# Image tower: patch convolution, attention and gated feed-forward over 64 images

A Trainium2 kernel in raw Bass, and a series of changes to it. Each change is traced through the code, then its result is given.

The kernel holds 3136 tokens of 64 images as columns over 128 partitions and works in eight groups of 392 columns. A first block does the patch convolution, its normalisation and a dense layer; a second does attention and routing; a third does the feed-forward in 32 chunks per group. In the third, the tensor engine's `up` fills one of four PSUM banks, the vector engine scales it twice, the scalar engine applies Gelu, and GpSimd adds the two halves into the eight-slot `hidden`. `down` then accumulates a group's 32 chunks in bank 6 or 7, with every fourth chunk multiplied in high and low parts, and `finish` adds bias and residual for the store. Each engine runs its own program, and within a block counting semaphores awaited with `wait_ge` order the handovers and the reuse of slots and banks.

## The inputs

The reference program's inputs, by name, type and shape:

~~~text
x: float32 [64, 112, 112, 3]
L0_tok_conv_w: float32 [16, 16, 15, 128]
L0_tok_conv_b: float32 [128]
L0_tok_gamma: float32 [128]
L0_tok_beta: float32 [128]
L0_tok_dense_w: float32 [128, 128]
L0_tok_dense_b: float32 [128]
L0_attn_gamma: float32 [128]
L0_attn_w_qkv: float32 [128, 1536]
L0_attn_w_out: float32 [512, 128]
L0_ffn_Wg: float32 [128, 8]
L0_ffn_W1: float32 [8, 128, 512]
L0_ffn_b1: float32 [8, 512]
L0_ffn_W2: float32 [8, 512, 128]
L0_ffn_b2: float32 [8, 128]
~~~

## The kernel

This version passes the check below. Parts that the changes do not touch are left out, as marked.

~~~python
from contextlib import ExitStack
import numpy as np
import concourse.bass as bass
from concourse import mybir
F32 = mybir.dt.float32
F32R = mybir.dt.float32r
F16 = mybir.dt.float16
ALU = mybir.AluOpType
ACT = mybir.ActivationFunctionType
AX_X = mybir.AxisListType.X
D = 128
N = 49
IMAGES = 64
GROUPS = 8
GI = IMAGES // GROUPS
T = GI * N
TOKENS = IMAGES * N
PATCH, SIDE, CH = 16, 7, 3
K_CONV = 960
KC = 8
KP = K_CONV // KC
PARTS = 4
PC = KC // PARTS
PAIRS = 4
HD = 64
QT = T // 4
EXPERTS, DFF = 8, 512
FC = EXPERTS * DFF // D
W1_PART = EXPERTS * DFF // GROUPS
TAB = 64
LOG_SCALE = 2.0 ** 20
RMS_FLOOR = (1e-8 ** 2 / D) * 1e-5
C_IDENT, C_CENTRE, C_HEADS, C_HEADROWS, C_NEGID, C_COS, C_SIN = 0, 128, 256, 384, 512, 561, 610
C_WIDTH = C_SIN + 49
V_CONVB, V_GAMMA, V_BETA, V_DENSEB, V_ATTNG, V_B1, V_B2 = 0, 1, 2, 3, 4, 5, 37
V_WIDTH = 45
def vit_tower(nc, patches, shifted_w, vectors, dense_w, w_qkv, w_out, w_gate, w1, w2, consts, out):
    with ExitStack() as ctx:
        def sem(name):
            return ctx.enter_context(nc.semaphore(name))
        def sb(name, shape, dt=F32, scope=ctx):
            return scope.enter_context(nc.sbuf_tensor(name, shape, dt))
        psum = ctx.enter_context(nc.psum_tensor("psum", [128, 8, 512], F32))
# ... lines 44 to 49 left out
        cols = sb("cols", [128, 4])
        eps_conv, eps_ln, ln_shift, b2_sum = (cols[:, i:i + 1] for i in range(4))
        residual = sb("residual", [128, TOKENS])
        normed = sb("normed", [128, TOKENS])
# ... lines 54 to 69 left out
        with ExitStack() as own:
            shifts = sb("shifts", [KP, PARTS, 5, KC * D // PARTS], F32, own)
            conv_w = sb("conv_w", [KP, KC, D], F32, own)
            conv_mean = sb("conv_mean", [KP, KC], F32, own)
            patch = sb("patch", [KP, KC, T], F32, own)
            dense_raw = sb("dense_raw", [128, D], F32, own)
            dense_g = sb("dense_g", [128, D], F32, own)
# ... lines 77 to 93 left out
            small_in = sem("small_in")
            shifts_in = [sem(f"shifts_in{c}") for c in range(PARTS)]
            qkv_in = sem("qkv_in")
            attn_in = sem("attn_in")
            ffn_in = sem("ffn_in")
            patch_in = [sem(f"patch_in{c}") for c in range(PARTS)]
            fills = sem("fills")
            fold = sem("fold")
# ... lines 102 to 110 left out
            swap_done = sem("swap_done")
            conv_done = sem("conv_done")
            y_out = sem("y_out")
            var1_done = sem("var1_done")
            log1_done = sem("log1_done")
            rstd1_done = sem("rstd1_done")
            y_normed_done = sem("y_normed_done")
            dense_done = sem("dense_done")
            square2_done = sem("square2_done")
            residual_done = sem("residual_done")
            var2_done = sem("var2_done")
            floored_done = sem("floored_done")
            log2_done = sem("log2_done")
            rstd2_done = sem("rstd2_done")
            normed_done = sem("normed_done")
            Y, VAR1, PLAIN, CENTRED, VAR2, BIAS = (psum[:, i, 0:T] for i in range(6))
            block = own.enter_context(nc.Block())
            @block.sync
            def _(sp):
                for c in range(PARTS):
                    sp.dma_start(shifts[:, c, :, :], shifted_w[:, c, :, :]).then_inc(shifts_in[c], 16)
                sp.dma_start(qkv_raw, w_qkv).then_inc(qkv_in, 16)
                def next_patches(g):
                    for c in range(PARTS):
                        sp.wait_ge(conv_done, (g - 1) * (PARTS) + c + 1)
                        sp.dma_start(patch[:, PC * c:PC * c + PC, :],
                                     patches[bass.ds(g, 1), :, PC * c:PC * c + PC, :].rearrange("a p c t -> p (a c) t")).then_inc(patch_in[c], 16)
                next_patches(1)
                sp.dma_start(w1_raw, w1).then_inc(ffn_in, 16)
                with sp.Fori(2, GROUPS) as g:
                    next_patches(g)
            @block.scalar
            def _(act):
                act.preload_act_table_set("natural_log_exp_and_others")
                for c in range(PARTS):
                    act.dma_start(patch[:, PC * c:PC * c + PC, :], patches[0, :, PC * c:PC * c + PC, :]).then_inc(patch_in[c], 16)
                act.dma_start(vec[:, :], vectors).then_inc(small_in, 16)
                act.dma_start(const[:, :], consts).then_inc(small_in, 16)
                act.dma_start(dense_raw[:, :], dense_w).then_inc(small_in, 16)
                act.dma_start(wo_sb[:, :, :], w_out).then_inc(attn_in, 16)
                act.dma_start(wg_sb[:, :], w_gate).then_inc(attn_in, 16)
                def leave_conv(g):
                    act.wait_ge(conv_done, (g + 1) * (PARTS))
                    if not (isinstance(g, int) and g == 0):
                        act.wait_ge(var1_done, g)
                    nc.scalar.activation(square[:, :], Y, ACT.Square, bias=conv_bc[:, 0:1]).then_inc(y_out, 1)
                    if not (isinstance(g, int) and g == 0):
                        act.wait_ge(y_normed_done, g)
                    nc.scalar.activation(y[:, :], Y, ACT.Identity, bias=conv_bc[:, 0:1]).then_inc(y_out, 1)
                def norm1(g):
                    act.wait_ge(var1_done, g + 1)
                    nc.scalar.activation(log1[:, :], VAR1, ACT.Ln, bias=eps_conv).then_inc(log1_done, 1)
                    act.wait_ge(log1_done, g + 1)
                    nc.scalar.activation(rstd1[:, :], log1[:, :], ACT.Exp, scale=-0.5).then_inc(rstd1_done, 1)
                def leave_dense(g):
                    act.wait_ge(dense_done, 2 * g + 1)
                    nc.scalar.activation(square2[:, :], CENTRED, ACT.Square, bias=dense_bc[:, 0:1]).then_inc(square2_done, 1)
                    act.wait_ge(dense_done, 2 * g + 2)
                    nc.scalar.activation(residual[:, bass.ds(g * T, T)], PLAIN, ACT.Identity, bias=dense_b[:, 0:1]).then_inc(residual_done, 1)
                def norm2(g):
                    act.wait_ge(floored_done, g + 1)
                    nc.scalar.activation(log2[:, :], floored[:, :], ACT.Ln, scale=LOG_SCALE).then_inc(log2_done, 1)
                    act.wait_ge(log2_done, g + 1)
                    if not (isinstance(g, int) and g == 0):
                        act.wait_ge(normed_done, g)
                    nc.scalar.activation(rstd2[:, :], log2[:, :], ACT.Exp, scale=-0.5, bias=ln_shift).then_inc(rstd2_done, 1)
                def split_w1(i):
                    here = bass.ds(i * W1_PART, W1_PART)
                    nc.scalar.activation(w1_hi[:, here], w1_raw[:, here], ACT.Copy).then_inc(w1_hi_done, 1)
                act.wait_ge(bias_ready, 3)
                leave_conv(0)
                norm1(0)
                act.wait_ge(qkv_steps, 1)
                nc.scalar.activation(wqk_hi[:, 0, :], qkv_raw[:, 0:8 * D], ACT.Copy).then_inc(qkv_hi_done, 1)
                nc.scalar.activation(wv_hi[:, :], qkv_raw[:, 8 * D:12 * D], ACT.Copy).then_inc(qkv_hi_done, 1)
                leave_conv(1)
                leave_dense(0)
                act.wait_ge(ffn_in, 16)
                split_w1(0)
                with act.Fori(2, GROUPS) as g:
                    norm2(g - 2)
                    norm1(g - 1)
                    split_w1(g - 1)
                    leave_conv(g)
                    leave_dense(g - 1)
                norm2(GROUPS - 2)
                norm1(GROUPS - 1)
                split_w1(GROUPS - 1)
                leave_dense(GROUPS - 1)
                norm2(GROUPS - 1)
            @block.vector
            def _(dve):
# ... lines 203 to 206 left out
                nc.vector.memset(ln_shift, 0.5 * float(np.log(LOG_SCALE))).then_inc(fills, 1)
                for c in range(PARTS):
                    here = conv_w[:, PC * c:PC * c + PC, :]
                    mean = conv_mean[:, PC * c:PC * c + PC]
                    shift = [shifts[:, c, k, :].rearrange("p (c d) -> p c d", c=PC) for k in range(5)]
                    at = 6 * c
                    dve.wait_ge(shifts_in[c], 16)
# ... lines 214 to 221 left out
                    dve.wait_ge(fold, at + 6)
                    nc.vector.tensor_tensor(here, here, mean.unsqueeze(2).broadcast_to([KP, PC, D]), ALU.subtract).then_inc(conv_ready, 1)
                dve.wait_ge(small_in, 48)
                nc.vector.tensor_scalar(dense_g[:, :], dense_raw[:, :], vec[:, V_GAMMA:V_GAMMA + 1], None, ALU.mult).then_inc(wprep, 1)
# ... lines 226 to 237 left out
                nc.vector.tensor_copy(heads_r[:, :], const[:, C_HEADS:C_HEADS + 128]).then_inc(wprep, 1)
                nc.vector.tensor_reduce(b2_sum, vec[:, V_B2:V_B2 + EXPERTS], AX_X, ALU.add).then_inc(wprep, 1)
                dve.wait_ge(wprep, 6)
                nc.vector.tensor_scalar(b2_sum, b2_sum, 2.0, None, ALU.mult).then_inc(wprep, 1)
                def scale1(g):
                    dve.wait_ge(rstd1_done, g + 1)
                    dve.wait_ge(y_out, 2 * g + 2)
                    if not (isinstance(g, int) and g == 0):
                        dve.wait_ge(dense_done, 2 * g)
                    nc.vector.tensor_tensor(y_normed[:, :], y[:, :], rstd1[:, :], ALU.mult).then_inc(y_normed_done, 1)
                def scale2(g):
                    dve.wait_ge(var2_done, g + 1)
                    if not (isinstance(g, int) and g == 0):
                        dve.wait_ge(log2_done, g)
                    nc.vector.tensor_scalar(floored[:, :], VAR2, RMS_FLOOR, None, ALU.max).then_inc(floored_done, 1)
# ... lines 253 to 256 left out
                for part, src in enumerate((wqk_hi, wqk_lo)):
# ... lines 258 to 264 left out
                    nc.vector.tensor_copy(outs[:, 1, :, 1], pairs[:, 0, :, 0]).then_inc(swap_done, 1)
                with dve.Fori(1, GROUPS) as g:
                    scale2(g - 1)
                    scale1(g)
                scale2(GROUPS - 1)
            @block.gpsimd
            def _(pool):
                for t in (k_hi, k_lo, *v_hi, *v_lo):
                    nc.gpsimd.memset(t[:, :, :, :].bitcast(F32), 0.0).then_inc(kv_fill, 1)
                pool.wait_ge(qkv_in, 16)
                pool.wait_ge(small_in, 48)
                nc.gpsimd.tensor_scalar(qkv_raw, qkv_raw, vec[:, V_ATTNG:V_ATTNG + 1], None, ALU.mult).then_inc(qkv_steps, 1)
                pool.wait_ge(qkv_hi_done, 2)
                nc.gpsimd.tensor_tensor(wv_lo[:, :], qkv_raw[:, 8 * D:12 * D], wv_hi[:, :].bitcast(F32), ALU.subtract).then_inc(qkv_steps, 1)
                nc.gpsimd.tensor_tensor(wqk_lo[:, 0, :], qkv_raw[:, 0:8 * D], wqk_hi[:, 0, :].bitcast(F32), ALU.subtract).then_inc(qkv_steps, 1)
                with pool.Fori(0, GROUPS) as i:
                    pool.wait_ge(w1_hi_done, i + 1)
                    here = bass.ds(i * W1_PART, W1_PART)
                    nc.gpsimd.tensor_tensor(w1_lo[:, here], w1_raw[:, here], w1_hi[:, here].bitcast(F32), ALU.subtract).then_inc(qkv_steps, 1)
            @block.tensor
            def _(pe):
                def conv(g, first, last):
                    if first == 0 and not (isinstance(g, int) and g == 0):
                        pe.wait_ge(y_out, 2 * g)
                    for c in range(first, last):
                        if c % PC == 0:
                            pe.wait_ge(patch_in[c // PC], 16 * g + 16)
                            if isinstance(g, int) and g == 0:
                                pe.wait_ge(conv_ready, c // PC + 1)
                        mm = pe.matmul(Y, conv_w[:, c, :], patch[:, c, :], start=(c == 0), stop=(c == KC - 1))
                        if c % PC == PC - 1:
                            mm.then_inc(conv_done, 1)
                def variance1(g):
                    pe.wait_ge(y_out, 2 * g + 1)
                    if not (isinstance(g, int) and g == 0):
                        pe.wait_ge(log1_done, g)
                    pe.matmul(VAR1, ones_mean[:, :], square[:, :], start=True, stop=True).then_inc(var1_done, 1)
                def dense(g):
                    pe.wait_ge(y_normed_done, g + 1)
                    if not (isinstance(g, int) and g == 0):
                        pe.wait_ge(normed_done, g)
                    pe.matmul(CENTRED, dense_c[:, :], y_normed[:, :], start=True, stop=True).then_inc(dense_done, 1)
                    if not (isinstance(g, int) and g == 0):
                        pe.wait_ge(residual_done, g)
                    pe.matmul(PLAIN, dense_g[:, :], y_normed[:, :], start=True, stop=True).then_inc(dense_done, 1)
                def variance2(g):
                    pe.wait_ge(square2_done, g + 1)
                    if not (isinstance(g, int) and g == 0):
                        pe.wait_ge(floored_done, g)
                    pe.matmul(VAR2, ones_mean[:, :], square2[:, :], start=True, stop=True).then_inc(var2_done, 1)
                conv(0, 0, KC)
                pe.wait_ge(dense_ready, 1)
                pe.matmul(BIAS[:, 0:1], centre, vec[:, V_CONVB:V_CONVB + 1], start=True, stop=True)
                pe.matmul(BIAS[:, 1:2], dense_raw[:, :], vec[:, V_BETA:V_BETA + 1], start=True, stop=True).then_inc(bias_mm, 1)
                pe.wait_ge(bias_ready, 2)
                pe.matmul(BIAS[:, 2:3], centre, dense_b[:, :], start=True, stop=True).then_inc(bias_mm, 1)
                pe.wait_ge(fills, 5)
                conv(1, 0, 3)
                variance1(0)
                conv(1, 3, KC)
                dense(0)
                with pe.Fori(2, GROUPS) as g:
                    conv(g, 0, 1)
                    variance2(g - 2)
                    conv(g, 1, 3)
                    variance1(g - 1)
                    conv(g, 3, KC)
                    dense(g - 1)
                variance2(GROUPS - 2)
                variance1(GROUPS - 1)
                dense(GROUPS - 1)
                variance2(GROUPS - 1)
        with ExitStack() as own:
# ... lines 338 to 403 left out
            WIDE = N + 1
            BANK_QK, BANK_SCORES, BANK_V = (RING, RING + 1), RING + 2, RING + 2
            K, Q = 0, 1
            V_ITEMS = GROUPS * GI // 2
            def images(tile, width=N):
                return tile[:, 0:GI * width].rearrange("p (b n) -> p b n", b=GI)
            def before(g, j, back):
                return (g, j - back) if j >= back else (g - 1, j - back + PAIRS)
            def v_item(g, j, odd):
                return (g, j + 1, odd) if j < 3 else (g + 1, 0, 1 - odd)
            def known(g):
                return isinstance(g, int)
            def exists(pair_or_group):
                g = pair_or_group[0] if isinstance(pair_or_group, tuple) else pair_or_group
                return not known(g) or 0 <= g < GROUPS
            LAST = GROUPS - 1
            def out_bank(g):
                return RING + 1 if known(g) and g == LAST else X0
            def spread_bank(g, i):
                if known(g) and g >= LAST - 1:
                    return ((RING, RING + 2), (LG, OUT))[g - (LAST - 1)][i]
                return X0
            FIRST, PAST = 3, GROUPS - 1
# ... lines 427 to 439 left out
            def _(pe):
                def project(g, j, odd, side):
# ... lines 442 to 444 left out
                    for swapped in range(2):
# ... lines 446 to 453 left out
                        pe.matmul(to, hi, x_lo[odd][:, :, 0:WIDE], start=False, stop=False)
                        pe.matmul(to, lo, x_hi[odd][:, :, 0:WIDE], start=False, stop=True).then_inc(proj_done, 1)
                def values(g, p, odd):
                    pe.wait_ge(x_lo_done, g + 1)
# ... lines 458 to 467 left out
                    pe.matmul(to, lo, wv_hi[:, :], start=False, stop=False)
                    pe.matmul(to, hi, wv_lo[:, :], start=False, stop=True).then_inc(values_done, 1)
                def scores(g, j):
                    n = PAIRS * g + j
# ... lines 472 to 497 left out
                def weigh(g, j, odd):
# ... lines 499 to 502 left out
                    pe.matmul(psum[:, DEN, 0:T], headrows[:, :], prob_hi[:, j % 2, :], start=True, stop=False)
                    pe.matmul(psum[:, DEN, 0:T], headrows[:, :], prob_lo[:, j % 2, :], start=False, stop=True).then_inc(den_done, 1)
                    if j == 0:
                        pe.wait_ge(v_lo_done, GI // 2 * (g + 1))
# ... lines 507 to 522 left out
                def centre_h(g):
                    pe.wait_ge(h1_done, g + 1)
                    if not (known(g) and g == 0):
                        pe.wait_ge(top_done, g)
                    pe.matmul(psum[:, X1, 0:T], centre, residual[:, bass.ds(g * T, T)], start=True, stop=True).then_inc(centre_done, 1)
                def variance3(g):
                    pe.wait_ge(square3_done, g + 1)
                    if not (known(g) and g == 0):
                        pe.wait_ge(scales_done, min(2 * g, 2 * (LAST - 1)) if known(g) else 2 * g)
                    if known(g) and g == LAST:
                        pe.wait_ge(log3_done, g)
                    pe.matmul(psum[:, X0, 0:T], ones_mean[:, :], square3[:, :], start=True, stop=True).then_inc(var3_done, 1)
                def router(g):
                    pe.wait_ge(ffn_x_done, g + 1)
                    for t in range(4):
                        mm = pe.matmul(psum[0:QT, X1, 8 * t:8 * t + 8], ffn_x[:, t * QT:t * QT + QT], wg_sb[:, :], start=True, stop=True)
                    mm.then_inc(router_done, 1)
                def spread(g, i):
# ... lines 541 to 543 left out
                    elif not (known(g) and g >= LAST - 1):
                        pe.wait_ge(h1_done, g + 2)
                    pe.matmul(psum[:, spread_bank(g, i), 0:T], ones[0:QT, :], weight_diag[:, 4 * i:4 * i + 4, :], start=True, stop=True).then_inc(spread_done, 1)
                def slot(g, j, odd):
                    out_proj = j == 3 and exists(g - 1) and not (known(g) and g > LAST)
# ... lines 549 to 593 left out
                def high_x(g, odd):
                    if not (known(g) and g < 2):
                        act.wait_ge(proj_done, 4 * PAIRS * (g - 1))
                        act.wait_ge(values_done, GI // 2 * (g - 1))
                    nc.scalar.activation(x_hi[odd][:, :, 0:N], normed[:, bass.ds(g * T, T)].rearrange("p (b n) -> p b n", b=GI),
                                         ACT.Copy).then_inc(x_hi_done, 1)
                def high_q(g, j):
                    act.wait_ge(rope_done, 2 * (PAIRS * g + j) + 2)
                    nc.scalar.activation(q_hi[:, j, :], q_sum[:, j % 2, :], ACT.Copy).then_inc(qk_hi_done, 1)
# ... lines 603 to 637 left out
                def square_h(g):
                    act.wait_ge(centre_done, g + 1)
                    if not (known(g) and g == 0):
                        act.wait_ge(ffn_x_done, g)
                    nc.scalar.activation(square3[:, :], psum[:, X1, 0:T], ACT.Square).then_inc(square3_done, 1)
                def norm3(g):
                    act.wait_ge(var3_done, g + 1)
                    nc.scalar.activation(rstd3[:, :], psum[:, X0, 0:T], ACT.Ln, bias=eps_ln).then_inc(log3_done, 1)
                    act.wait_ge(log3_done, g + 1)
                    nc.scalar.activation(rstd3[:, :], rstd3[:, :], ACT.Exp, scale=-0.5).then_inc(rstd3_done, 1)
                def router_ratio(g):
                    act.wait_ge(small_done, 4 * g + 1)
                    nc.scalar.activation(ratio[:, :], gap[:, :], ACT.Exp).then_inc(ratio_done, 1)
                def keep_input(g):
                    act.wait_ge(ffn_x_done, g + 1)
                    nc.scalar.activation(normed[:, bass.ds(g * T, T)], ffn_x[:, :], ACT.Copy).then_inc(ffn_in_done, 1)
                def keep_scales(g, i):
                    act.wait_ge(spread_done, 2 * g + i + 1)
                    nc.scalar.activation(scales[:, bass.ds(g, 1), i * T:i * T + T], psum[:, spread_bank(g, i), 0:T].unsqueeze(1), ACT.Copy).then_inc(scales_done, 1)
# ... lines 657 to 736 left out
                def add_residual(g):
                    dve.wait_ge(attn_done, g + 1)
                    here = residual[:, bass.ds(g * T, T)]
                    nc.vector.tensor_tensor(here, psum[:, out_bank(g), 0:T], here, ALU.add).then_inc(h1_done, 1)
                def norm_ffn(g):
                    dve.wait_ge(rstd3_done, g + 1)
                    if not (known(g) and g == 0):
                        dve.wait_ge(ffn_in_done, g)
                    nc.vector.tensor_tensor(ffn_x[:, :], psum[:, X1, 0:T], rstd3[:, :], ALU.mult).then_inc(ffn_x_done, 1)
# ... lines 746 to 751 left out
                def weights_sum(g):
                    dve.wait_ge(ratio_done, g + 1)
                    nc.vector.tensor_scalar(den2[:, :], ratio[:, :], 1.0, None, ALU.add).then_inc(small_done, 1)
                def weights_first(g):
                    dve.wait_ge(small_done, 4 * g + 2)
                    nc.vector.reciprocal(weight[:, 0, :], den2[:, :]).then_inc(small_done, 1)
                def weights_second(g):
                    dve.wait_ge(small_done, 4 * g + 3)
                    nc.vector.tensor_tensor(weight[:, 1, :], weight[:, 0, :], ratio[:, :], ALU.mult).then_inc(small_done, 1)
                def weights_diag(g, i):
                    dve.wait_ge(small_done, 4 * g + 4)
                    nc.vector.tensor_tensor(weight_diag[:, 4 * i:4 * i + 4, :], weight[:, i, :].unsqueeze(2).broadcast_to([QT, 4, QT]),
                                            ident[0:QT, 0:QT].unsqueeze(1).broadcast_to([QT, 4, QT]), ALU.mult).then_inc(diag_done, 1)
# ... lines 765 to 816 left out
            def _(pool):
                def rope_sum(g, j, side):
                    n = PAIRS * g + j
                    if not (known(g) and n < 2):
                        pool.wait_ge(low_k_done, 2 * (n - 1))
                        pool.wait_ge(low_q_done, n - 1)
                    pool.wait_ge(term_done[2 * side], n + 1)
                    pool.wait_ge(term_done[2 * side + 1], n + 1)
                    to = (k_sum, q_sum)[side]
                    nc.gpsimd.tensor_tensor(to[:, j % 2, :], term[:, 2 * side, :], term[:, 2 * side + 1, :], ALU.add).then_inc(rope_done, 1)
                def low_k(g, j):
                    n = PAIRS * g + j
                    for h in range(2):
                        rows = slice(TAB * h, TAB * h + TAB)
                        pool.wait_ge(qk_hi_done, 3 * n + 1 + h)
                        if h:
                            pool.wait_ge(low_k_done, 2 * n + 1)
                        nc.gpsimd.tensor_tensor(k_lo[rows, j, :, TAB * h:TAB * h + N], images(k_sum[rows, j % 2, :]),
                                                k_hi[rows, j, :, TAB * h:TAB * h + N], ALU.subtract).then_inc(low_k_done, 1)
                    pool.wait_ge(low_k_done, 2 * n + 2)
                def low_q(g, j):
                    n = PAIRS * g + j
                    pool.wait_ge(rope_done, 2 * n + 2)
                    pool.wait_ge(qk_hi_done, 3 * n + 3)
                    nc.gpsimd.tensor_tensor(q_lo[:, j, :], q_sum[:, j % 2, :], q_hi[:, j, :], ALU.subtract).then_inc(low_q_done, 1)
                def negate(g, j):
                    n = PAIRS * g + j
                    pool.wait_ge(max_done, n + 1)
                    if not (known(g) and n < 2):
                        pool.wait_ge(logits_done, n - 1)
                    nc.gpsimd.tensor_tensor(neg_max[:, j % 2, :].rearrange("p (b n) -> p b n", b=GI),
                                            row_max[:, j % 2, :].unsqueeze(2).broadcast_to([128, GI, N]), neg_id, ALU.mult).then_inc(neg_done, 1)
                def slot(g, j):
                    if exists(before(g, j, 2)):
                        negate(*before(g, j, 2))
                    if exists(before(g, j, 1)):
                        low_q(*before(g, j, 1))
                    if exists(g):
                        rope_sum(g, j, K)
                    if exists(before(g, j, 1)):
                        low_k(*before(g, j, 1))
                    if exists(g):
                        rope_sum(g, j, Q)
                for j in range(PAIRS):
                    slot(0, j)
                with pool.Fori(1, GROUPS) as g:
                    for j in range(PAIRS):
                        slot(g, j)
                slot(GROUPS, 0)
                slot(GROUPS, 1)
        two.close()
        with ExitStack() as own:
            DEPTH = 4
            HIDDEN = 8
            LEAD = 6
            SPLIT_EVERY = 4
            f_hi = sb("f_hi", [128, TOKENS], F32R, own)
            f_lo = sb("f_lo", [128, TOKENS], F32R, own)
            w2_sb = sb("w2_sb", [128, FC, D], F32, own)
            scaled = sb("scaled", [128, DEPTH, 2 * T], F32, own)
            act_out = sb("act_out", [128, DEPTH, 2 * T], F32, own)
            hidden = sb("hidden", [128, HIDDEN, T], F32, own)
            hidden_hi = sb("hidden_hi", [128, 2, T], F32R, own)
            hidden_lo = sb("hidden_lo", [128, 2, T], F32R, own)
            w2_hi = sb("w2_hi", [128, FC // SPLIT_EVERY, D], F32R, own)
            w2_lo = sb("w2_lo", [128, FC // SPLIT_EVERY, D], F32R, own)
            result = sb("result", [128, 2, T], F32, own)
            W2_PARTS = 8
            w2_in = [sem(f"w2_in{i}") for i in range(W2_PARTS)]
            f_hi_done = sem("f_hi_done")
            f_split = sem("f_split")
            up_done = sem("up_done")
            scaled_done = sem("scaled_done")
            gelu_done = sem("gelu_done")
            hidden_done = sem("hidden_done")
            w2_hi_done = sem("w2_hi_done")
            w2_lo_done = sem("w2_lo_done")
            hidden_hi_done = sem("hidden_hi_done")
            hidden_lo_done = sem("hidden_lo_done")
            down_done = sem("down_done")
            result_done = sem("result_done")
            stored = sem("stored")
            SUM = (6, 7)
            HIGH_LAG, LOW_LAG = 2, 4
            def in_parts(c):
                return c % SPLIT_EVERY == SPLIT_EVERY - 1
            def part_count(g, c):
                return FC // SPLIT_EVERY * g + c // SPLIT_EVERY
            block = own.enter_context(nc.Block())
            @block.tensor
            def _(pe):
                def up(g, c):
                    n = FC * g + c
                    if c == 0:
                        pe.wait_ge(f_split, g + 1)
                    if not (isinstance(g, int) and n < DEPTH):
                        pe.wait_ge(scaled_done, n - DEPTH + 1)
                    xs = bass.ds(g * T, T)
                    to = psum[:, c % DEPTH, 0:T]
                    ws = slice(c * D, c * D + D)
                    pe.matmul(to, w1_hi[:, ws], f_hi[:, xs], start=True, stop=False)
                    pe.matmul(to, w1_hi[:, ws], f_lo[:, xs], start=False, stop=False)
                    pe.matmul(to, w1_lo[:, ws], f_hi[:, xs], start=False, stop=True).then_inc(up_done, 1)
                def down(g, c, odd):
                    if c == 0 and not (isinstance(g, int) and g < 2):
                        pe.wait_ge(result_done, g - 1)
                    to = psum[:, SUM[odd], 0:T]
                    if in_parts(c):
                        part = part_count(g, c)
                        if isinstance(g, int) and g == 0:
                            pe.wait_ge(w2_lo_done, part + 1)
                        pe.wait_ge(hidden_lo_done, part + 1)
                        w = c // SPLIT_EVERY
                        pe.matmul(to, w2_hi[:, w, :], hidden_hi[:, w % 2, :], start=False, stop=False)
                        pe.matmul(to, w2_hi[:, w, :], hidden_lo[:, w % 2, :], start=False, stop=False)
                        pe.matmul(to, w2_lo[:, w, :], hidden_hi[:, w % 2, :], start=False, stop=(c == FC - 1)).then_inc(down_done, 1)
                        return
                    pe.wait_ge(hidden_done, FC * g + c + 1)
                    if isinstance(g, int) and g == 0 and c % (FC // W2_PARTS) == 0:
                        pe.wait_ge(w2_in[c // (FC // W2_PARTS)], 16)
                    pe.matmul(to, w2_sb[:, c, :], hidden[:, c % HIDDEN, :], start=(c == 0), stop=False).then_inc(down_done, 1)
                for c in range(LEAD):
                    up(0, c)
                for c in range(LEAD, FC):
                    up(0, c)
                    down(0, c - LEAD, 0)
                pe.wait_ge(w2_in[W2_PARTS - 1], 16)
                pe.wait_ge(w2_lo_done, FC // SPLIT_EVERY)
                def group(g, odd):
                    for c in range(FC):
                        up(g, c)
                        if c < LEAD:
                            down(g - 1, FC - LEAD + c, 1 - odd)
                        else:
                            down(g, c - LEAD, odd)
                with pe.Fori(1, GROUPS - 2, 2) as g:
                    group(g, 1)
                    group(g + 1, 0)
                group(GROUPS - 1, 1)
                for c in range(FC - LEAD, FC):
                    down(GROUPS - 1, c, 1)
            @block.vector
            def _(dve):
                def split(g):
                    here = bass.ds(g * T, T)
                    nc.vector.tensor_copy(f_hi[:, here], normed[:, here]).then_inc(f_hi_done, 1)
                    dve.wait_ge(f_hi_done, g + 1)
                    nc.vector.tensor_tensor(f_lo[:, here], normed[:, here], f_hi[:, here].bitcast(F32), ALU.subtract).then_inc(f_split, 1)
                def scale(g, c):
                    n = FC * g + c
                    dve.wait_ge(up_done, n + 1)
                    if not (isinstance(g, int) and n < DEPTH):
                        dve.wait_ge(gelu_done, n - DEPTH + 1)
                    nc.vector.tensor_tensor(scaled[:, c % DEPTH, :].rearrange("p (i t) -> p i t", i=2),
                                            psum[:, c % DEPTH, 0:T].unsqueeze(1).broadcast_to([128, 2, T]),
                                            scales[:, bass.ds(g, 1), :].rearrange("p a (i t) -> p (a i) t", i=2),
                                            ALU.mult).then_inc(scaled_done, 1)
                def low_w2(w):
                    dve.wait_ge(w2_hi_done, w + 1)
                    c = SPLIT_EVERY * w + SPLIT_EVERY - 1
                    nc.vector.tensor_tensor(w2_lo[:, w, :], w2_sb[:, c, :], w2_hi[:, w, :].bitcast(F32), ALU.subtract).then_inc(w2_lo_done, 1)
                def low_hidden(g, c):
                    part = part_count(g, c)
                    dve.wait_ge(hidden_hi_done, part + 1)
                    if not (isinstance(g, int) and part < 2):
                        dve.wait_ge(down_done, FC * g + c - 2 * SPLIT_EVERY + 1)
                    at = c // SPLIT_EVERY % 2
                    nc.vector.tensor_tensor(hidden_lo[:, at, :], hidden[:, c % HIDDEN, :], hidden_hi[:, at, :].bitcast(F32), ALU.subtract).then_inc(hidden_lo_done, 1)
                def finish(g, odd):
                    dve.wait_ge(down_done, FC * (g + 1))
                    if not (isinstance(g, int) and g == 0):
                        dve.wait_ge(stored, 16 * g)
                    nc.vector.scalar_tensor_tensor(out=result[:, 0, :], in0=psum[:, SUM[odd], 0:T], scalar=b2_sum,
                                                   in1=residual[:, bass.ds(g * T, T)], op0=ALU.add, op1=ALU.add).then_inc(result_done, 1)
                def chunk(g, c):
                    scale(g, c)
                    if isinstance(g, int) and g == 0 and c % SPLIT_EVERY == 2:
                        low_w2(c // SPLIT_EVERY)
                    at = c - LOW_LAG
                    if in_parts(at % FC) and not (isinstance(g, int) and g == 0 and at < 0):
                        low_hidden(g if at >= 0 else g - 1, at % FC)
                split(0)
                for c in range(FC):
                    chunk(0, c)
                    if c == FC // 2:
                        split(1)
                def group(g, odd, more=True):
                    for c in range(FC):
                        if c == LEAD + 1:
                            finish(g - 1, 1 - odd)
                        chunk(g, c)
                        if c == FC // 2 and more:
                            split(g + 1)
                with dve.Fori(1, GROUPS - 2, 2) as g:
                    group(g, 1)
                    group(g + 1, 0)
                group(GROUPS - 1, 1, more=False)
                low_hidden(GROUPS - 1, FC - 1)
                finish(GROUPS - 1, 1)
            @block.scalar
            def _(act):
                def gelu(g, c):
                    n = FC * g + c
                    act.wait_ge(scaled_done, n + 1)
                    if not (isinstance(g, int) and n < DEPTH):
                        act.wait_ge(hidden_done, n - DEPTH + 1)
                    nc.scalar.activation(act_out[:, c % DEPTH, :], scaled[:, c % DEPTH, :], ACT.Gelu,
                                         bias=vec[:, V_B1 + c:V_B1 + c + 1]).then_inc(gelu_done, 1)
                def high_w2(w):
                    c = SPLIT_EVERY * w + SPLIT_EVERY - 1
                    act.wait_ge(w2_in[c // (FC // W2_PARTS)], 16)
                    nc.scalar.activation(w2_hi[:, w, :], w2_sb[:, c, :], ACT.Copy).then_inc(w2_hi_done, 1)
                def high_hidden(g, c):
                    part = part_count(g, c)
                    act.wait_ge(hidden_done, FC * g + c + 1)
                    if not (isinstance(g, int) and part < 2):
                        act.wait_ge(down_done, FC * g + c - 2 * SPLIT_EVERY + 1)
                    nc.scalar.activation(hidden_hi[:, c // SPLIT_EVERY % 2, :], hidden[:, c % HIDDEN, :], ACT.Copy).then_inc(hidden_hi_done, 1)
                def chunk(g, c):
                    gelu(g, c)
                    if isinstance(g, int) and g == 0 and c % SPLIT_EVERY == 0:
                        high_w2(c // SPLIT_EVERY)
                    at = c - HIGH_LAG
                    if in_parts(at % FC) and not (isinstance(g, int) and g == 0 and at < 0):
                        high_hidden(g if at >= 0 else g - 1, at % FC)
                act.preload_act_table(ACT.Gelu)
                for c in range(FC):
                    chunk(0, c)
                with act.Fori(1, GROUPS) as g:
                    for c in range(FC):
                        chunk(g, c)
                high_hidden(GROUPS - 1, FC - 1)
            @block.gpsimd
            def _(pool):
                def add(g, c):
                    n = FC * g + c
                    pool.wait_ge(gelu_done, n + 1)
                    if not (isinstance(g, int) and n < HIDDEN):
                        pool.wait_ge(down_done, n - HIDDEN + 1)
                    nc.gpsimd.tensor_tensor(hidden[:, c % HIDDEN, :], act_out[:, c % DEPTH, 0:T], act_out[:, c % DEPTH, T:2 * T],
                                            ALU.add).then_inc(hidden_done, 1)
                for c in range(FC):
                    add(0, c)
                with pool.Fori(1, GROUPS) as g:
                    for c in range(FC):
                        add(g, c)
            @block.sync
            def _(sp):
                for i in range(W2_PARTS):
                    part = slice(i * FC // W2_PARTS, (i + 1) * FC // W2_PARTS)
                    sp.dma_start(w2_sb[:, part, :], w2[:, part, :]).then_inc(w2_in[i], 16)
                with sp.Fori(0, GROUPS) as g:
                    sp.wait_ge(result_done, g + 1)
                    sp.dma_start(out[:, bass.ds(g * T, T)], result[:, 0, :]).then_inc(stored, 16)
                sp.wait_ge(stored, 16 * GROUPS)
def _constants():
    c = np.zeros((128, C_WIDTH), np.float32)
# ... lines 1074 to 1087 left out
def _patch_order():
    return [(a, b) for a in range(-1, PATCH + 1) for b in range(-1, PATCH + 1)
            if not (a in (-1, PATCH) and b in (-1, PATCH))]
# ... lines 1091 to 1100 left out
def _layout_conv(w):
# ... lines 1102 to 1105 left out
    order = np.array(_patch_order()) + 1
    out = out[:, order[:, 0], order[:, 1]].reshape(5, PARTS, PC, KP, D)
    return np.ascontiguousarray(out.transpose(3, 1, 0, 2, 4).reshape(KP, PARTS, 5, PC * D))
def kernel(x, L0_tok_conv_w, L0_tok_conv_b, L0_tok_gamma, L0_tok_beta, L0_tok_dense_w, L0_tok_dense_b,
           L0_attn_gamma, L0_attn_w_qkv, L0_attn_w_out, L0_ffn_Wg, L0_ffn_W1, L0_ffn_b1, L0_ffn_W2, L0_ffn_b2):
    import concourse.bacc as bacc
    from concourse.bass_utils import run_bass_kernel_spmd
    def arr(a):
        return np.asarray(a)
# ... lines 1115 to 1120 left out
    arrays = {
        "patches": _layout_patches(arr(x)),
        "shifted_w": _layout_conv(arr(L0_tok_conv_w)),
        "vectors": vectors,
# ... lines 1125 to 1132 left out
    arrays = {k: np.ascontiguousarray(v) for k, v in arrays.items()}
    nc = bacc.Bacc("TRN2", target_bir_lowering=False, num_devices=1)
    ins = [nc.dram_tensor(f"in_{k}", v.shape, mybir.dt.from_np(v.dtype), kind="ExternalInput").ap() for k, v in arrays.items()]
    out = nc.dram_tensor("out_0", (D, TOKENS), F32, kind="ExternalOutput").ap()
# ... lines 1137 to 1141 left out
~~~

## The check

Each version is built for the chip and then run in the instruction-level simulator with its race detector on. The run must end, and the outputs must be finite and agree with the reference within bounds. A version can fail by a data race (a PSUM bank conflict among them), a semaphore race, a deadlock, NaN or inf, wrong values, a read of memory that it has not written, or a refusal by the build. The simulator fills memory that was never written with NaN and refuses most reads of bytes that still belong to an earlier tile.

## Change 1, to the kernel above

~~~diff
--- before.py
+++ after.py
@@ -129,6 +129,7 @@
             def _(sp):
                 for c in range(PARTS):
                     sp.dma_start(shifts[:, c, :, :], shifted_w[:, c, :, :]).then_inc(shifts_in[c], 16)
+                    sp.dma_start(patch[:, PC * c:PC * c + PC, :], patches[0, :, PC * c:PC * c + PC, :]).then_inc(patch_in[c], 16)
                 sp.dma_start(qkv_raw, w_qkv).then_inc(qkv_in, 16)
                 def next_patches(g):
                     for c in range(PARTS):
@@ -142,8 +143,6 @@
             @block.scalar
             def _(act):
                 act.preload_act_table_set("natural_log_exp_and_others")
-                for c in range(PARTS):
-                    act.dma_start(patch[:, PC * c:PC * c + PC, :], patches[0, :, PC * c:PC * c + PC, :]).then_inc(patch_in[c], 16)
                 act.dma_start(vec[:, :], vectors).then_inc(small_in, 16)
                 act.dma_start(const[:, :], consts).then_inc(small_in, 16)
                 act.dma_start(dense_raw[:, :], dense_w).then_inc(small_in, 16)
@@ -896,8 +895,8 @@
             down_done = sem("down_done")
             result_done = sem("result_done")
             stored = sem("stored")
-            SUM = (6, 7)
-            HIGH_LAG, LOW_LAG = 2, 4
+            SUM = 7
+            HIGH_LAG, LOW_LAG = 4, 5
             def in_parts(c):
                 return c % SPLIT_EVERY == SPLIT_EVERY - 1
             def part_count(g, c):
@@ -917,10 +916,10 @@
                     pe.matmul(to, w1_hi[:, ws], f_hi[:, xs], start=True, stop=False)
                     pe.matmul(to, w1_hi[:, ws], f_lo[:, xs], start=False, stop=False)
                     pe.matmul(to, w1_lo[:, ws], f_hi[:, xs], start=False, stop=True).then_inc(up_done, 1)
-                def down(g, c, odd):
-                    if c == 0 and not (isinstance(g, int) and g < 2):
-                        pe.wait_ge(result_done, g - 1)
-                    to = psum[:, SUM[odd], 0:T]
+                def down(g, c):
+                    if c == 0 and not (isinstance(g, int) and g == 0):
+                        pe.wait_ge(result_done, g)
+                    to = psum[:, SUM, 0:T]
                     if in_parts(c):
                         part = part_count(g, c)
                         if isinstance(g, int) and g == 0:
@@ -939,22 +938,18 @@
                     up(0, c)
                 for c in range(LEAD, FC):
                     up(0, c)
-                    down(0, c - LEAD, 0)
+                    down(0, c - LEAD)
                 pe.wait_ge(w2_in[W2_PARTS - 1], 16)
                 pe.wait_ge(w2_lo_done, FC // SPLIT_EVERY)
-                def group(g, odd):
+                with pe.Fori(1, GROUPS) as g:
                     for c in range(FC):
                         up(g, c)
                         if c < LEAD:
-                            down(g - 1, FC - LEAD + c, 1 - odd)
+                            down(g - 1, FC - LEAD + c)
                         else:
-                            down(g, c - LEAD, odd)
-                with pe.Fori(1, GROUPS - 2, 2) as g:
-                    group(g, 1)
-                    group(g + 1, 0)
-                group(GROUPS - 1, 1)
+                            down(g, c - LEAD)
                 for c in range(FC - LEAD, FC):
-                    down(GROUPS - 1, c, 1)
+                    down(GROUPS - 1, c)
             @block.vector
             def _(dve):
                 def split(g):
@@ -982,11 +977,11 @@
                         dve.wait_ge(down_done, FC * g + c - 2 * SPLIT_EVERY + 1)
                     at = c // SPLIT_EVERY % 2
                     nc.vector.tensor_tensor(hidden_lo[:, at, :], hidden[:, c % HIDDEN, :], hidden_hi[:, at, :].bitcast(F32), ALU.subtract).then_inc(hidden_lo_done, 1)
-                def finish(g, odd):
+                def finish(g):
                     dve.wait_ge(down_done, FC * (g + 1))
                     if not (isinstance(g, int) and g == 0):
                         dve.wait_ge(stored, 16 * g)
-                    nc.vector.scalar_tensor_tensor(out=result[:, 0, :], in0=psum[:, SUM[odd], 0:T], scalar=b2_sum,
+                    nc.vector.scalar_tensor_tensor(out=result[:, 0, :], in0=psum[:, SUM, 0:T], scalar=b2_sum,
                                                    in1=residual[:, bass.ds(g * T, T)], op0=ALU.add, op1=ALU.add).then_inc(result_done, 1)
                 def chunk(g, c):
                     scale(g, c)
@@ -1000,19 +995,20 @@
                     chunk(0, c)
                     if c == FC // 2:
                         split(1)
-                def group(g, odd, more=True):
+                with dve.Fori(1, GROUPS - 1) as g:
                     for c in range(FC):
-                        if c == LEAD + 1:
-                            finish(g - 1, 1 - odd)
+                        if c == LEAD:
+                            finish(g - 1)
                         chunk(g, c)
-                        if c == FC // 2 and more:
+                        if c == FC // 2:
                             split(g + 1)
-                with dve.Fori(1, GROUPS - 2, 2) as g:
-                    group(g, 1)
-                    group(g + 1, 0)
-                group(GROUPS - 1, 1, more=False)
-                low_hidden(GROUPS - 1, FC - 1)
-                finish(GROUPS - 1, 1)
+                last = GROUPS - 1
+                for c in range(FC):
+                    if c == LEAD:
+                        finish(last - 1)
+                    chunk(last, c)
+                low_hidden(last, FC - 1)
+                finish(last)
             @block.scalar
             def _(act):
                 def gelu(g, c):
~~~

The change issues the first `patch` loads from the sync queue, accumulates every group's `down` in bank 7, moves `finish` to `c == LEAD`, and sets `HIGH_LAG, LOW_LAG` to 4, 5. Two things are to be checked: whether each `down(g, 0)` starts bank 7 only after `finish(g - 1)` has read it, and whether `low_hidden` runs once, in order, for every `in_parts` chunk through the last group.

`finish(g - 1)` reads bank 7, and its increment brings `result_done` to g. `down(g, 0)` follows `up(g, 6)` and first runs `pe.wait_ge(result_done, g)`. `finish(g - 1)` waits for 32 * g counts of `down_done`; the last belongs to `down(g - 1, 31)`, issued after `up(g, 5)` and so ahead of that wait. Bank 7 is restarted only after it is read.

On the vector engine `at = c - LOW_LAG` runs from -5 to 26. Its `in_parts` hits are 3, 7, ..., 23, and -5 and -1, which mean chunks 27 and 31 of the group before. Group 7 has no successor, and `low_hidden(last, FC - 1)` covers chunk 31 alone. Chunk 27 of group 7 gets no `low_hidden`.

`high_hidden` does reach chunk 27, so the closing call runs and lifts `hidden_lo_done` from 62 to 63. `down(7, 27)` needs 63, passes on that increment and reads chunk 19's remainder in slot 0. `down(7, 31)` needs 64. `down_done` stays at 255, `finish(last)` waits for 256, and the sync queue waits for `result_done` 8. The run deadlocks.

Verdict: it deadlocks.

Result: the version deadlocked.

~~~text
DeadlockException: Deadlock detected!
simulate(): machine quiescent with 11 timeline(s) still parked — deadlock:
  The program has branches, so an instruction said to be still to come may never run.
  Core 0: PE is stuck at I-5799 (Matmult, kernel.py:929): hidden_lo_done (Sem197) is 63 and must be >= 64. Everything found on this core that adds to it has run; DVE I-6322 (TensorTensor, kernel.py:979) is the last in program order.
  Core 0: ACT is stuck at I-6973 (EventSemaphore, just after kernel.py:1030): barrier_Pool_Activation_PE_DVE_SP_release (Sem97) is 0 and must be >= 1. PL I-6982 (EventSemaphore) would add 4, but comes 1 instruction after I-6981, where PL is stuck.
[cut]
~~~

## Change 2, to the kernel above

~~~diff
--- before.py
+++ after.py
@@ -129,6 +129,7 @@
             def _(sp):
                 for c in range(PARTS):
                     sp.dma_start(shifts[:, c, :, :], shifted_w[:, c, :, :]).then_inc(shifts_in[c], 16)
+                    sp.dma_start(patch[:, PC * c:PC * c + PC, :], patches[0, :, PC * c:PC * c + PC, :]).then_inc(patch_in[c], 16)
                 sp.dma_start(qkv_raw, w_qkv).then_inc(qkv_in, 16)
                 def next_patches(g):
                     for c in range(PARTS):
@@ -142,8 +143,6 @@
             @block.scalar
             def _(act):
                 act.preload_act_table_set("natural_log_exp_and_others")
-                for c in range(PARTS):
-                    act.dma_start(patch[:, PC * c:PC * c + PC, :], patches[0, :, PC * c:PC * c + PC, :]).then_inc(patch_in[c], 16)
                 act.dma_start(vec[:, :], vectors).then_inc(small_in, 16)
                 act.dma_start(const[:, :], consts).then_inc(small_in, 16)
                 act.dma_start(dense_raw[:, :], dense_w).then_inc(small_in, 16)
@@ -896,7 +895,7 @@
             down_done = sem("down_done")
             result_done = sem("result_done")
             stored = sem("stored")
-            SUM = (6, 7)
+            SUM = 7
             HIGH_LAG, LOW_LAG = 2, 4
             def in_parts(c):
                 return c % SPLIT_EVERY == SPLIT_EVERY - 1
@@ -917,10 +916,10 @@
                     pe.matmul(to, w1_hi[:, ws], f_hi[:, xs], start=True, stop=False)
                     pe.matmul(to, w1_hi[:, ws], f_lo[:, xs], start=False, stop=False)
                     pe.matmul(to, w1_lo[:, ws], f_hi[:, xs], start=False, stop=True).then_inc(up_done, 1)
-                def down(g, c, odd):
-                    if c == 0 and not (isinstance(g, int) and g < 2):
-                        pe.wait_ge(result_done, g - 1)
-                    to = psum[:, SUM[odd], 0:T]
+                def down(g, c):
+                    if c == 0 and not (isinstance(g, int) and g == 0):
+                        pe.wait_ge(result_done, g)
+                    to = psum[:, SUM, 0:T]
                     if in_parts(c):
                         part = part_count(g, c)
                         if isinstance(g, int) and g == 0:
@@ -939,22 +938,18 @@
                     up(0, c)
                 for c in range(LEAD, FC):
                     up(0, c)
-                    down(0, c - LEAD, 0)
+                    down(0, c - LEAD)
                 pe.wait_ge(w2_in[W2_PARTS - 1], 16)
                 pe.wait_ge(w2_lo_done, FC // SPLIT_EVERY)
-                def group(g, odd):
+                with pe.Fori(1, GROUPS) as g:
                     for c in range(FC):
                         up(g, c)
                         if c < LEAD:
-                            down(g - 1, FC - LEAD + c, 1 - odd)
+                            down(g - 1, FC - LEAD + c)
                         else:
-                            down(g, c - LEAD, odd)
-                with pe.Fori(1, GROUPS - 2, 2) as g:
-                    group(g, 1)
-                    group(g + 1, 0)
-                group(GROUPS - 1, 1)
+                            down(g, c - LEAD)
                 for c in range(FC - LEAD, FC):
-                    down(GROUPS - 1, c, 1)
+                    down(GROUPS - 1, c)
             @block.vector
             def _(dve):
                 def split(g):
@@ -982,11 +977,11 @@
                         dve.wait_ge(down_done, FC * g + c - 2 * SPLIT_EVERY + 1)
                     at = c // SPLIT_EVERY % 2
                     nc.vector.tensor_tensor(hidden_lo[:, at, :], hidden[:, c % HIDDEN, :], hidden_hi[:, at, :].bitcast(F32), ALU.subtract).then_inc(hidden_lo_done, 1)
-                def finish(g, odd):
+                def finish(g):
                     dve.wait_ge(down_done, FC * (g + 1))
                     if not (isinstance(g, int) and g == 0):
                         dve.wait_ge(stored, 16 * g)
-                    nc.vector.scalar_tensor_tensor(out=result[:, 0, :], in0=psum[:, SUM[odd], 0:T], scalar=b2_sum,
+                    nc.vector.scalar_tensor_tensor(out=result[:, 0, :], in0=psum[:, SUM, 0:T], scalar=b2_sum,
                                                    in1=residual[:, bass.ds(g * T, T)], op0=ALU.add, op1=ALU.add).then_inc(result_done, 1)
                 def chunk(g, c):
                     scale(g, c)
@@ -1000,19 +995,20 @@
                     chunk(0, c)
                     if c == FC // 2:
                         split(1)
-                def group(g, odd, more=True):
+                with dve.Fori(1, GROUPS - 1) as g:
                     for c in range(FC):
-                        if c == LEAD + 1:
-                            finish(g - 1, 1 - odd)
+                        if c == LEAD:
+                            finish(g - 1)
                         chunk(g, c)
-                        if c == FC // 2 and more:
+                        if c == FC // 2:
                             split(g + 1)
-                with dve.Fori(1, GROUPS - 2, 2) as g:
-                    group(g, 1)
-                    group(g + 1, 0)
-                group(GROUPS - 1, 1, more=False)
-                low_hidden(GROUPS - 1, FC - 1)
-                finish(GROUPS - 1, 1)
+                last = GROUPS - 1
+                for c in range(FC):
+                    if c == LEAD:
+                        finish(last - 1)
+                    chunk(last, c)
+                low_hidden(last, FC - 1)
+                finish(last)
             @block.scalar
             def _(act):
                 def gelu(g, c):
~~~

The change issues the first `patch` loads from the sync queue, accumulates every group's `down` in bank 7 instead of two alternating banks, and calls `finish` at `c == LEAD`. Two things are to be checked: whether `finish(g - 1)` can reach its `down_done` count using only chunks issued before it, and whether `down(g, 0)` overwrites bank 7 only after the matching `result_done`.

`finish(g - 1)` stands before `chunk(g, 6)` and waits for `down_done` at 32 * g. The last count comes from `down(g - 1, 31)`, issued after `up(g, 5)`, which needs `scale(g, 1)`. That `down` also needs `hidden_lo_done` at 8 * g, from `low_hidden(g - 1, 31)`, issued in chunk 3 where `at` is -1. Its `hidden_hi_done` count follows `gelu(g, 1)`, which needs `scale(g, 1)`. The vector engine has issued scales 0 to 5 before `finish`, so nothing from chunk 6 onward is needed.

`down(g, 0)` has `start=True` on bank 7 and comes after `up(g, 6)`, which waits only for `scale(g, 2)`. It waits for `result_done` at g, and `finish(g - 1)` supplies the g-th increment. The Trainium skill, page "PSUM — Partial Sum Buffer", states that an increment attached to an engine instruction fires on its completion, so the read is over. `up` uses banks 0 to 3 and touches no byte of bank 7. For group 7, `low_hidden(last, FC - 1)` lets `down(7, 31)` bring `down_done` to the 256 that `finish(last)` awaits.

Verdict: it passes the check.

Result: the version passed the check.

## Change 3, on top of change 2

~~~diff
--- before.py
+++ after.py
@@ -867,7 +867,7 @@
         with ExitStack() as own:
             DEPTH = 4
             HIDDEN = 8
-            LEAD = 6
+            LEAD = 5
             SPLIT_EVERY = 4
             f_hi = sb("f_hi", [128, TOKENS], F32R, own)
             f_lo = sb("f_lo", [128, TOKENS], F32R, own)
~~~

The change lowers `LEAD` from 6 to 5, so each `down` follows its `up` by five chunks and `finish` runs one chunk earlier. Two things are to be checked: whether `hidden_lo_done` for an `in_parts` chunk can arrive without any `up` queued behind the `down` that waits for it, and whether `finish(g - 1)` at the new `LEAD` still follows `low_hidden(g - 1, FC - 1)`.

Let n be a chunk's running number, FC * g + c. The tensor engine issues `down` n after `up` n + 5. For an `in_parts` chunk the vector engine issues `low_hidden` after `scale` n + 4, which needs `up` n + 4 and `gelu` n. The scalar engine issues `high_hidden` after `gelu` n + 2, which needs `scale` n + 2 and `add` n - 2. `high_hidden` itself needs `add` n and `down` n - 8; `add` n needs `gelu` n and that same `down`. Every `up` in this chain is n + 4 or lower and every `down` precedes n, so the awaited count arrives with one `up` to spare.

`finish(g - 1)` now stands before `chunk(g, 5)`. `low_hidden(g - 1, FC - 1)` is issued where `at = c - LOW_LAG` is -1, in chunk 3, two chunks earlier. `down(g - 1, 31)` follows `up(g, 4)`, which needs `scale(g, 0)`, already issued. `finish` therefore reaches 32 * g. `down(g, 0)` follows `up(g, 5)`, which needs `scale(g, 1)`, and then waits for `result_done` at g, so bank 7 has been read.

Verdict: it passes the check.

Result: the version passed the check.

## Change 4, on top of change 3

~~~diff
--- before.py
+++ after.py
@@ -867,7 +867,7 @@
         with ExitStack() as own:
             DEPTH = 4
             HIDDEN = 8
-            LEAD = 5
+            LEAD = 7
             SPLIT_EVERY = 4
             f_hi = sb("f_hi", [128, TOKENS], F32R, own)
             f_lo = sb("f_lo", [128, TOKENS], F32R, own)
@@ -896,7 +896,7 @@
             result_done = sem("result_done")
             stored = sem("stored")
             SUM = 7
-            HIGH_LAG, LOW_LAG = 2, 4
+            HIGH_LAG, LOW_LAG = 3, 4
             def in_parts(c):
                 return c % SPLIT_EVERY == SPLIT_EVERY - 1
             def part_count(g, c):
~~~

The change raises `LEAD` from 5 to 7 and `HIGH_LAG` from 2 to 3. Two things are to be checked: whether the `HIDDEN` slots of `hidden` let `add`, `gelu`, `scale` and `up` advance far enough for every `down` seven chunks back, and whether every `w2_in` part is waited for before its first `down`, in the group 0 loop or just after it.

Let n be a chunk's running number, FC * g + c. `down` n follows `up` n + 7, which needs `scale` n + 3, then `gelu` n - 1, `add` n - 5 and `down` n - 13. `add` n refills a slot of `hidden` after `down` n - 8. For an `in_parts` chunk `high_hidden` follows `gelu` n + 3, which needs `scale` n + 3 and `add` n - 1; `low_hidden` follows `scale` n + 4, which needs `up` n + 4 and `gelu` n. No step needs `down` n or an `up` past n + 7, so eight slots suffice. In the last chunk's case `low_hidden` falls in chunk 3 of the next group, ahead of `finish` at chunk 7.

The group 0 loop over c from 7 to 31 issues `down(0, 0)` to `down(0, 24)`. Waits on `w2_in` stand at chunks 0, 4, ..., 24, which are parts 0 to 6. Chunks 25 to 27 belong to part 6, already awaited. Chunks 28 to 31 are part 7, awaited by `pe.wait_ge(w2_in[W2_PARTS - 1], 16)` before the loop over g, beside the wait for all eight `w2_lo_done`. Every part is covered.

Verdict: it passes the check.

Result: the version passed the check.

## Change 5, on top of change 2

~~~diff
--- before.py
+++ after.py
@@ -896,7 +896,7 @@
             result_done = sem("result_done")
             stored = sem("stored")
             SUM = 7
-            HIGH_LAG, LOW_LAG = 2, 4
+            HIGH_LAG, LOW_LAG = 2, 3
             def in_parts(c):
                 return c % SPLIT_EVERY == SPLIT_EVERY - 1
             def part_count(g, c):
~~~

The change lowers `LOW_LAG` from 4 to 3, so the vector engine issues each `low_hidden` one chunk earlier. Two things are to be checked: whether `hidden_hi_done` for that chunk can arrive without any `scale` the vector engine issues after the waiting `low_hidden`, and whether the loop and the closing `low_hidden(last, FC - 1)` cover each `in_parts` chunk exactly once.

Let n be a chunk's running number, FC * g + c. The vector engine issues `low_hidden` for chunk n after `scale` n + 3. It waits for `hidden_hi_done`, which the scalar engine raises after `gelu` n + 2. That `gelu` needs `scale` n + 2 and `add` n - 2. `high_hidden` needs `add` n, hence `gelu` n, and `down` n - 8, whose own `low_hidden` stood in chunk n - 5. The highest `scale` in the chain is n + 2, already issued. In group 0 `low_w2` stands ahead of `low_hidden` in the same chunk, and its `high_w2` was issued two chunks earlier on the scalar engine.

`at = c - LOW_LAG` runs from -3 to 28. The hits 3, 7, ..., 27 give seven calls in each of eight groups. The hit -1, in chunk 2, gives chunk 31 of the group before; group 0 skips it, so groups 1 to 7 give seven calls. `low_hidden(last, FC - 1)` adds the last one: 56 + 7 + 1 = 64, each chunk once and in order. Chunk 2 also lies ahead of `finish(g - 1)` at chunk 6.

Verdict: it passes the check.

Result: the version passed the check.

## Change 6, on top of change 5

~~~diff
--- before.py
+++ after.py
@@ -896,7 +896,7 @@
             result_done = sem("result_done")
             stored = sem("stored")
             SUM = 7
-            HIGH_LAG, LOW_LAG = 2, 3
+            HIGH_LAG, LOW_LAG = 1, 3
             def in_parts(c):
                 return c % SPLIT_EVERY == SPLIT_EVERY - 1
             def part_count(g, c):
~~~

The change lowers `HIGH_LAG` from 2 to 1, so the scalar engine issues each `high_hidden` after the next chunk's `gelu`. Two things are to be checked: whether the `hidden_done` and `down_done` counts awaited in `high_hidden` can arrive without any later `gelu`, and whether in group 0 `high_w2` and `high_hidden`, now in one chunk, can both proceed in that order.

Let n be a chunk's running number, FC * g + c. The scalar engine issues `high_hidden` for chunk n after `gelu` n + 1. Its `hidden_done` count of n + 1 comes from `add` n, which needs `gelu` n and `down` n - 8. Its `down_done` count of n - 7 comes from that same `down`. `down` n - 8 follows `up` n - 2, which needs `scale` n - 6; its `low_hidden` stood in vector chunk n - 5, and `scale` n - 5 needs `gelu` n - 9. Its `high_hidden` stood in scalar chunk n - 7. No `gelu` past n + 1 is involved.

In group 0 `high_w2` runs when c is a multiple of 4, and `high_hidden` for chunk c - 1 now follows it there. `high_w2` waits only for a `w2_in` part, and the sync queue issues all eight loads before its first wait. The Trainium skill, page "DMA: Bandwidth & Descriptors", states that the full 16 means all data landed. `high_hidden` for chunk c - 1 needs `down` of chunk c - 9, whose `low_w2` depends on a `high_w2` issued twelve chunks earlier. Both proceed.

Verdict: it passes the check.

Result: the version passed the check.

## Change 7, on top of change 2

~~~diff
--- before.py
+++ after.py
@@ -896,7 +896,7 @@
             result_done = sem("result_done")
             stored = sem("stored")
             SUM = 7
-            HIGH_LAG, LOW_LAG = 2, 4
+            HIGH_LAG, LOW_LAG = 3, 4
             def in_parts(c):
                 return c % SPLIT_EVERY == SPLIT_EVERY - 1
             def part_count(g, c):
~~~

The change raises `HIGH_LAG` from 2 to 3, so the scalar engine issues each `high_hidden` one chunk later, with `LOW_LAG` still 4. Two things are to be checked: whether `low_hidden` can receive `hidden_hi_done` without a `scale` that follows it on the vector engine, and whether the loop and the closing `high_hidden(GROUPS - 1, FC - 1)` cover every `in_parts` chunk once.

Let n be a chunk's running number, FC * g + c. The vector engine issues `low_hidden` for an `in_parts` chunk after `scale` n + 4. The scalar engine issues `high_hidden` after `gelu` n + 3, which needs `scale` n + 3 and `add` n - 1. `high_hidden` also needs `add` n, hence `gelu` n, and `down` n - 8, which waits for a `low_hidden` issued in vector chunk n - 4. The highest `scale` needed is n + 3, issued one chunk before the wait. On the tensor engine `down` n follows `up` n + 6, past the `up` n + 4 that `scale` n + 4 reads, so no circle forms there.

`at = c - HIGH_LAG` runs from -3 to 28. The hits 3, 7, ..., 27 give seven calls in each group, the last in chunk 30. The hit -1, in chunk 2, gives chunk 31 of the group before and is skipped in group 0. Eight groups give 56, groups 1 to 7 give seven more, and `high_hidden(GROUPS - 1, FC - 1)` gives the 64th. `low_hidden` makes the same 64 calls, with chunk 31 in chunk 3, ahead of `finish` at chunk 6.

Verdict: it passes the check.

Result: the version passed the check.
